# A change to a kernel

A Trainium2 kernel in raw Bass. Each change is traced through the code before it is run; then its result is given, and at the end why.

## The inputs

From the reference program:

~~~python
kernel_name = 'mk_seq_preln_d1_jaxref_r4_d07f15'
_drawn_inputs = setup_inputs
def setup_inputs(seed: int=0):
    np.random.seed(seed)
    _w = jnp.asarray
    def _L0_attn_setup():
        import jax, jax.numpy as jnp
        import numpy as np
        D_MODEL = 256
        NUM_HEADS = 16
        D_HEAD = 64
        N_CTX = 512
        BATCH = 2
        SEQ = 512
        NEG = 10000000000.0
        key = jax.random.key(seed)
        kx, kk, kq, kv, ko = jax.random.split(key, 5)
        s = 1.0 / np.sqrt(D_MODEL)
        x = jax.random.normal(kx, (BATCH, SEQ, D_MODEL), dtype=jnp.float32)
        W_K = jax.random.normal(kk, (NUM_HEADS, D_HEAD, D_MODEL), dtype=jnp.float32) * s
        W_Q = jax.random.normal(kq, (NUM_HEADS, D_HEAD, D_MODEL), dtype=jnp.float32) * s
        W_V = jax.random.normal(kv, (NUM_HEADS, D_HEAD, D_MODEL), dtype=jnp.float32) * s
        W_O = jax.random.normal(ko, (D_MODEL, D_HEAD * NUM_HEADS), dtype=jnp.float32) * s
        return {'x': x, 'W_K': W_K, 'W_Q': W_Q, 'W_V': W_V, 'W_O': W_O}
    _L0_attn_in = _L0_attn_setup()
    def _L0_ffn_setup():
        import jax, jax.numpy as jnp
        import numpy as np
        NUM_EXPERTS = 8
        TOP_K = 2
        D_MODEL = 256
        EXPERT_CAP = 128
        B, S = (4, 512)
        key = jax.random.key(seed)
        ks = jax.random.split(key, 4)
        scale = 1.0 / np.sqrt(D_MODEL)
        x = jax.random.normal(ks[0], (B, S, D_MODEL), dtype=jnp.float32)
        gate_w = jax.random.normal(ks[1], (D_MODEL, NUM_EXPERTS), dtype=jnp.float32) * scale
        w1 = jax.random.normal(ks[2], (NUM_EXPERTS, D_MODEL, EXPERT_CAP), dtype=jnp.float32) * scale
        b1 = jnp.zeros((NUM_EXPERTS, EXPERT_CAP), dtype=jnp.float32)
        w2 = jax.random.normal(ks[3], (NUM_EXPERTS, EXPERT_CAP, D_MODEL), dtype=jnp.float32) * (1.0 / np.sqrt(EXPERT_CAP))
        b2 = jnp.zeros((NUM_EXPERTS, D_MODEL), dtype=jnp.float32)
        return {'x': x, 'gate_w': gate_w, 'w1': w1, 'b1': b1, 'w2': w2, 'b2': b2}
    _L0_ffn_in = _L0_ffn_setup()
    _d = {'L0_attn_x': _L0_attn_in['x'], 'L0_attn_W_K': _L0_attn_in['W_K'], 'L0_attn_W_Q': _L0_attn_in['W_Q'], 'L0_attn_W_V': _L0_attn_in['W_V'], 'L0_attn_W_O': _L0_attn_in['W_O'], 'L0_ffn_gate_w': _L0_ffn_in['gate_w'], 'L0_ffn_w1': _L0_ffn_in['w1'], 'L0_ffn_b1': _L0_ffn_in['b1'], 'L0_ffn_w2': _L0_ffn_in['w2'], 'L0_ffn_b2': _L0_ffn_in['b2']}
    _x0 = _d['L0_attn_x']
    _d['L0_attn_x'] = jax.random.normal(jax.random.fold_in(jax.random.key(seed), 1), (8, 512, 256), dtype=_x0.dtype)
    del _x0
    return _d
def setup_inputs(seed=0):
    import zlib
    import numpy as np
    out = dict(_drawn_inputs(seed))
    spreads = {'L0_ffn_b1': (0.0, 0.1), 'L0_ffn_b2': (0.0, 0.1)}
    factors = {}
    for name, (base, spread) in spreads.items():
        noise = np.random.default_rng([zlib.crc32(name.encode()), seed]).standard_normal(out[name].shape)
        drawn = base * np.exp(spread * noise) if base else spread * noise
        out[name] = jnp.asarray(drawn.astype(out[name].dtype))
    for name, factor in factors.items():
        out[name] = (out[name] * factor).astype(out[name].dtype)
    return out
~~~

## The kernel

This version passes the check below. Parts that the changes do not touch are left out, as marked.

~~~python
from contextlib import ExitStack
import itertools
import concourse.bass as bass
from concourse import mybir
ALU = mybir.AluOpType
ACT = mybir.ActivationFunctionType
AX = mybir.AxisListType
F32 = mybir.dt.float32
F32R = mybir.dt.float32r
I32 = mybir.dt.int32
U32 = mybir.dt.uint32
P = 128
# ... lines 13 to 19 left out
def need(eng, sem, count):
    if count > 0:
        eng.wait_ge(sem, count)
def build_layer(nc, x, wq_t, wk_t, wv_t, wo_t, gate_w, w1, b1_t, w2, b2, out):
    NB, SEQ, D = x.shape
    F = wq_t.shape[1]
    NE, _, CAP = w1.shape
    DH = 64
    NH = F // DH
    NPAIR = NH // 2
    NT = SEQ // P
# ... lines 31 to 34 left out
    SW = P * NT * (NT + 1) // 2
    WSZ = NC * F
    NS = NSPARSE
    ND = NB - NS
# ... lines 39 to 41 left out
    PT_AT = {0: 0, 1: 512, 3: 896, 2: 1024}
# ... lines 43 to 83 left out
    def routed(r, part):
        count = sum(sum(STEPS[i < NS]) for i in range(r))
        return count + sum(STEPS[r < NS][:part + 1])
    GB = 2 * P
    REGION = NS * SEQ + GB
# ... lines 89 to 97 stand in the diff
    with ExitStack() as ctx:
        def sb(name, shape, dt=F32):
            return ctx.enter_context(nc.sbuf_tensor(name, shape, dt))
        def bank(name):
            return ctx.enter_context(nc.psum_tensor(name, [P, BANK], F32))
        def sem(name):
            return ctx.enter_context(nc.semaphore(name))
# ... lines 105 to 111 stand in the diff
        s_sb = sb("s_sb", [P, 2, SW])
        pt_sb = sb("pt_sb", [P, 2, 2, SW])
        zT = sb("zT", [P, 2, HALF, SEQ], F32R)
        mask = sb("mask", [P, SEQ])
        ident = sb("ident", [P, P])
        earlier = sb("earlier", [P, P], F32R)
# ... lines 118 to 123 left out
        euler = sb("euler", [P, 1])
        neg_max = sb("neg_max", [P, 2, NT])
# ... lines 126 to 132 stand in the diff
        mv_moe = sb("mv_moe", [P, NT, 2])
        mean_moe = sb("mean_moe", [P, NT])
# ... lines 135 to 137 left out
        before = sb("before", [P, NE, NE])
        logit = sb("logit", [P, NT, NE])
        lmax = sb("lmax", [P, NT])
        gate = sb("gate", [P, NT, NE])
# ... lines 142 to 148 stand in the diff
        tab_int = sb("tab_int", [P, 2 * NBLK + NE], I32)
        index = sb("index", [P, NT, 2], U32)
        def w_part(i, part):
            return w_split[:, (2 * i + part) * WSZ:(2 * i + part + 1) * WSZ]
        def w_quarter(i, part, a):
            return w_part(i, part)[:, a * SEQ:(a + 1) * SEQ]
        def w_half(i, half):
            return w_part(i, 0)[:, half * 2 * SEQ:(half + 1) * 2 * SEQ].rearrange("p (a n) -> p a n", a=2)
        wk, wq, wv = ([w_part(i, r).rearrange("p (c f) -> p c f", c=NC) for r in range(2)] for i in range(3))
        wo = [w_part(3, r).rearrange("p (g d) -> p g d", g=NG) for r in range(2)]
        w_raw = [buf[:, :, 0:WSZ // 2] for buf in (pt_sb[:, 0], pt_sb[:, 1], s_sb, pt_sb[:, 1])]
        w1s = [w_part(2, r).rearrange("p (e c h) -> p e c h", e=NE, c=NC) for r in range(2)]
        w2s = [w_part(1, r).rearrange("p (e d) -> p e d", e=NE) for r in range(2)]
# ... lines 162 to 170 stand in the diff
        w1_raw = w2_raw = v_sb[:, :, 0:SEQ]
        spare = xn[:, :, :].rearrange("p t d -> p (t d)")
        b2_raw = spare[:, 768:768 + D]
        h_sb = [s_sb[:, r, 0:SEQ] for r in range(2)]
# ... lines 175 to 177 left out
        xg = [xnT[:, 1, i // 2, i % 2, :].bitcast(F32) for i in range(NXG)]
        xgT = [s_sb[:, i, SEQ:2 * SEQ] for i in range(2)]
        hg_parts = [[q_stk[:, 1, i, r * GB:(r + 1) * GB] for r in range(2)] for i in range(2)]
        w1_now = [s_sb[:, i, 2 * SEQ:2 * SEQ + NC * CAP] for i in range(2)]
# ... lines 182 to 188 stand in the diff
               + [w_part(3, r).bitcast(F32) for r in range(2)])
# ... lines 190 to 214 left out
        yg_bank = pt_bank
# ... lines 216 to 233 left out
        z_ready, z_hi, z_lo = sem("z_ready"), sem("z_hi"), sem("z_lo")
# ... lines 235 to 238 left out
        d_scatter = sem("d_scatter")
# ... lines 240 to 245 stand in the diff
        d_xg = [sem(f"d_xg{i}") for i in range(NXG)]
        d_yg = [sem(f"d_yg{i}") for i in range(NYG)]
# ... lines 248 to 250 left out
        pad_set, route_set = sem("pad_route_set"), sem("route_set")
# ... lines 252 to 258 stand in the diff
        selT_made, selT_ready = sem("selT_made"), sem("selT_ready")
        GATES_BESIDE, COMPARE_BESIDE, SELECT_BESIDE, WEIGHTS_BESIDE = 1, 2, (3, 4), 8
        STATS_BESIDE, RSQRT_IN, NORM_IN, MXT_IN, LOGITS_BESIDE = (5, 6, 7), 5, (13, 14, 15, 16), (19, 21), 24
# ... lines 262 to 270 stand in the diff
        SENT_IN = {3: SENT[0:4], 4: SENT[4:6], 5: SENT[6:8]}
# ... lines 272 to 281 left out
        def x_tiles(b, t, n):
            return x_sb[:, (b * NT + t) * D:(b * NT + t + n) * D]
        block = ctx.enter_context(nc.Block())
        @block.sync
        def _(sp):
            sp.dma_start(x_tiles(0, 0, NT).rearrange("p (t d) -> p t d", t=NT),
                         x[0].rearrange("(t p) d -> p t d", p=P)).then_inc(d_x0, 16)
            weights = [w.rearrange("(c p) f -> p c f", p=P) for w in (wk_t, wq_t, wv_t)]
            for i in range(3):
                sp.dma_start(w_raw[i], weights[i]).then_inc(d_w[i], 16)
# ... lines 292 to 307 left out
            for e in (0, 4):
                first = weight_slot(e)
                sp.dma_start(b1_sb[:, first:first + 13:4].unsqueeze(2), b1_t[:, e:e + 4].unsqueeze(2),
                             allow_slow_non_contiguous=True)\
                  .then_inc(d_small, 16)
            sp.dma_start(gate_raw[:, :, :], gate_w.rearrange("(c p) e -> p c e", p=P)).then_inc(d_small, 16)
# ... lines 314 to 336 stand in the diff
                if pair > 2:
# ... lines 338 to 343 left out
            duplicate(NPAIR * NB - 5)
# ... lines 345 to 347 left out
            sp.wait_ge(z_ready, NPAIR * (NB - 1) + HALF)
# ... lines 349 to 357 left out
            def load_block(j):
                row = sp.value_load(tab_row[0:1, j:j + 1], min_val=0, max_val=NROWS - GB)
                need(sp, xgT_ready, j - NXG + 1)
                sp.dma_start(xg[j % NXG].rearrange("p (s d) -> p s d", s=2),
                             xs[bass.ds(row, GB), 0:D].rearrange("(p s) d -> p s d", s=2)).then_inc(d_xg[j % NXG], 16)
# ... lines 363 to 370 stand in the diff
                    sp.wait_ge(w2_lo, a + 1)
# ... lines 372 to 375 left out
            sp.wait_ge(d_pad, 16 * (2 * (NE - 1) + 2 * NE))
            sp.wait_ge(tab_step, TAB_ALL)
            sp.wait_ge(kq_ready, 2 * NPAIR * NB)
            for j in range(NXG):
                load_block(j)
            load_w1_again((0, 1))
            sp.wait_ge(zero_set, 1)
# ... lines 383 to 388 stand in the diff
                             b2s[1][32 * t:32 * t + NE, :].bitcast(F32)).then_inc(d_b2lo, 16)
            for j in range(NXG, NBLK):
                load_block(j)
            def store_result(b):
# ... lines 393 to 399 stand in the diff
                sp.wait_ge(d_yg[i], 32 * len(range(i, NBLK, NYG)))
# ... lines 401 to 407 stand in the diff
                if r == NS - 3:
                    sp.wait_ge(res_ready, 2)
                    store_result(NS)
            for u in range(2):
                sp.wait_ge(res_ready, 3 + u)
                sp.dma_start(out[NB - 1][u * 2 * P:(u + 1) * 2 * P, :].rearrange("(t p) d -> p t d", p=P),
                             x_tiles(NB - 1, 2 * u, 2).rearrange("p (t d) -> p t d", t=2)).then_inc(d_out, 16)
            sp.wait_ge(d_out, 16 * (NB + 1))
        @block.gpsimd
        def _(pool):
# ... lines 418 to 420 left out
            pool.memset(mask[:, :], 0.0).then_inc(const_set, 1)
# ... lines 422 to 424 left out
            pool.affine_select(out=ident[:, :], in_=ident[:, :], compare_op=ALU.not_equal, fill=1.0,
                               base=0, pattern=[[-1, P]], channel_multiplier=1).then_inc(const_set, 1)
            pool.affine_select(out=mask[:, SEQ - P:SEQ], in_=mask[:, SEQ - P:SEQ], compare_op=ALU.is_ge,
                               fill=-NEG, base=0, pattern=[[-1, P]], channel_multiplier=1).then_inc(const_set, 1)
            pool.affine_select(out=before[:, :, :], in_=before[:, :, :], compare_op=ALU.is_ge, fill=0.0,
                               base=-1, pattern=[[1, NE], [-1, NE]], channel_multiplier=0).then_inc(const_set, 1)
            pool.iota(free_route.bitcast(I32), [[P, 2 * (NE - 1)]], base=2 * NS * SEQ + NE * GB, channel_multiplier=1)                .then_inc(pad_set, 1)
            def rsqrt(b):
                pool.wait_ge(ln_step, 2 * b + 2)
                pool.tensor_scalar(var_eps[:, :], bn_mv[:, :, 1], EPS, None, ALU.add).then_inc(pool_step, 1)
                pool.wait_ge(pool_step, b + 1)
                pool.tensor_tensor(rstd[:, :], var_eps[:, :], minus_half[:, :], ALU.pow).then_inc(rstd_ready, 1)
            def rsqrt_moe(b):
                pool.wait_ge(ln_moe_step, 2 * b + 2)
                pool.tensor_scalar(var_moe[:, :], mv_moe[:, :, 1], EPS, None, ALU.add).then_inc(moe_pool_step, 1)
# ... lines 440 to 442 left out
            def shift(b):
                pool.wait_ge(rstd_moe_ready, b + 1)
                pool.wait_ge(ln_moe_step, 2 * b + 3)
                pool.tensor_tensor(shift_moe[:, :], mean_moe[:, :], rstd_moe[:, :], ALU.mult).then_inc(shift_ready, 1)
# ... lines 447 to 453 left out
            def beats(r):
# ... lines 455 to 461 left out
                pool.tensor_tensor(rank_a, read_a, read_b, ALU.add).then_inc(route_step, 1)
            def weight_lo(i):
                pool.wait_ge(w_hi, i + 1)
                pool.tensor_tensor(w_part(i, 1).rearrange("p (c f) -> p c f", c=2), w_raw[i],
                                   w_part(i, 0).rearrange("p (c f) -> p c f", c=2).bitcast(F32), ALU.subtract)\
                    .then_inc(vo_lo, 1)
            def scatter(r, sent):
                if sent[0] == SENT[0]:
                    pool.wait_ge(route_step, routed(r, WEIGHTS))
# ... lines 471 to 477 stand in the diff
                                            xn[:, t, :], None).then_inc(d_scatter, 16)
            def w1_low(parts):
                for a in parts:
                    pool.wait_ge(moe_w_hi, a // 2 + 1)
                    pool.tensor_tensor(w_quarter(2, 1, a), w1_raw[:, a, :],
                                       w_quarter(2, 0, a).bitcast(F32), ALU.subtract).then_inc(w1_lo, 1)
            def w2_low(parts):
                for a in parts:
                    pool.wait_ge(moe_w_hi, a // 2 + 3)
                    pool.tensor_tensor(w_quarter(1, 1, a), w2_raw[:, a, :],
                                       w_quarter(1, 0, a).bitcast(F32), ALU.subtract).then_inc(w2_lo, 1)
# ... lines 489 to 518 left out
                        pool.memset(b2_raw, 0.0).then_inc(zero_set, 1)
            def block_scatter(j):
# ... lines 521 to 527 stand in the diff
            for j in range(NBLK):
                block_scatter(j)
# ... lines 530 to 533 left out
        def _(act):
            def weight_hi(src, dst, landed, count, done):
                act.wait_ge(landed, count)
                act.activation(dst, src, ACT.Copy).then_inc(done, 1)
            def attention_weight_hi(i, count=16):
                weight_hi(w_raw[i], w_part(i, 0).rearrange("p (c f) -> p c f", c=2), d_w[i], count, w_hi)
            def xnt_hi(unit, bank=aux_bank):
                act.wait_ge(aux_ready, aux_at[unit] + 1)
                act.activation(unit_parts(unit)[:, 0, unit[2], :], bank[:, :], ACT.Copy).then_inc(xn_hi, 1)
            def take_unit(unit, bank=aux_bank):
                kind, b, n = unit
                if kind in ("v0", "v1"):
                    half = 0 if kind == "v0" else 1
# ... lines 547 to 570 left out
            def pt_copy(head, unit):
# ... lines 572 to 574 left out
                at = PT_AT[tiles[0]]
# ... lines 576 to 580 left out
            def z_part(pair):
                act.wait_ge(z_ready, pair + 1)
                need(act, aux_ready, z_used(pair % NPAIR, pair // NPAIR))
                act.activation(zT[:, 0, pair % HALF, :], z_bank[:, :], ACT.Copy).then_inc(z_hi, 1)
            def gate_exp(r):
                act.wait_ge(route_step, routed(r, HEAD))
                act.activation(gate[:, :, :], logit[:, :, :], ACT.Exp).then_inc(route_exp, 1)
            def prepare_experts(b, h):
# ... lines 589 to 594 left out
                if b == NB - 1 and h in W1_HI_IN:
                    half = W1_HI_IN[h]
                    weight_hi(w1_raw[:, 2 * half:2 * half + 2, :], w_half(2, half), d_w1, 16 * NT, moe_w_hi)
                if b == NB - 1 and h in W2_HI_IN:
                    half = W2_HI_IN[h]
# ... lines 600 to 657 left out
            def hidden(j):
# ... lines 659 to 664 left out
                act.activation(hg_parts[j % 2][0], hg[j % 2], ACT.Copy).then_inc(hg_hi, 1)
# ... lines 666 to 671 left out
            act.wait_ge(tab_step, TAB_ALL)
# ... lines 673 to 678 left out
            def selT_copy(m):
                act.wait_ge(selT_made, m + 1)
                for t in range(NT):
                    act.activation(selT[m][32 * t:32 * t + 32, t * P:(t + 1) * P],
                                   selT_bank[32 * t:32 * t + 32, 0:P], ACT.Copy).then_inc(selT_ready, 1)
            def normalise_moe(t):
# ... lines 685 to 687 left out
                last = act.activation(xn[:, t, 0:D], x_tiles(NB - 1, t, 1), ACT.Identity,
                                      bias=shift_moe[:, t:t + 1], scale=rstd_moe[:, t:t + 1])
                if t == NT - 1:
                    last.then_inc(xm_ready, 1)
            for j in range(NBLK):
# ... lines 693 to 696 left out
                if j in SELT_ZERO_IN:
                    act.activation(selT[SELT_ZERO_IN.index(j)].rearrange("p (a n) -> p a n", a=2),
                                   mask[:, 0:SEQ // 2].unsqueeze(1).broadcast_to([P, 2, SEQ // 2]), ACT.Copy)
                if j == SELT_IN + 1:
                    selT_copy(0)
                if j in NORM_IN:
                    normalise_moe(NORM_IN.index(j))
                if j - 1 in MXT_IN:
# ... lines 705 to 710 stand in the diff
                    act.wait_ge(up_ready, n + 1)
                    need(act, h_lo_ready, n - 1)
                    act.activation(h_sb[e % 2], up_bank[n % 4][:, :], ACT.Gelu, bias=b1_sb[:, weight_slot(e):weight_slot(e) + 1])\
                       .then_inc(h_ready, 1)
# ... lines 715 to 720 stand in the diff
        def _(dve):
            def weight_lo(src, hi, dst, ready, count, done):
                dve.wait_ge(ready, count)
                dve.tensor_tensor(dst, src, hi.bitcast(F32), ALU.subtract).then_inc(done, 1)
            def stats(b):
                for t in range(NT):
                    last = dve.bn_stats(bn_parts[:, t, :], x_tiles(b, t, 1))
# ... lines 728 to 766 left out
            def xnt_lo(unit, bank=aux_bank):
                parts, u = unit_parts(unit), unit[2]
                dve.wait_ge(xn_hi, split_at[unit] + 1)
                dve.tensor_tensor(parts[:, 1, u, :], bank[:, :], parts[:, 0, u, :].bitcast(F32),
                                  ALU.subtract).then_inc(aux_free, 1)
# ... lines 772 to 808 left out
            def z_part(pair):
                dve.wait_ge(z_hi, pair + 1)
                dve.tensor_tensor(zT[:, 1, pair % HALF, :], z_bank[:, :], zT[:, 0, pair % HALF, :].bitcast(F32),
                                  ALU.subtract).then_inc(z_lo, 1)
# ... lines 813 to 819 left out
                def link(ins):
                    step[0] += 1
                    ins.then_inc(route_step, 1)
                    dve.wait_ge(route_step, step[0])
                return link
            tile_bc = [P, NT, NE]
            def take_logits(r):
                n = aux_at["logits", r, 0]
                dve.wait_ge(aux_ready, n + 1)
                parts = logit_part.rearrange("p (t r e) -> p t e r", t=NT, r=2)
                dve.tensor_reduce(logit[:, :, :], parts, AX.X, ALU.add).then_inc(aux_free, 1)
# ... lines 831 to 848 left out
            def select(r, part=None):
# ... lines 850 to 859 left out
                if r < NS:
# ... lines 861 to 863 left out
                    for t in range(1, NT):
                        link(dve.tensor_tensor(upto[:, t, :], upto[:, t - 1, :].bitcast(F32), chosen[:, t, :], ALU.add))
                else:
                    need(dve, selT_made, r - NS)
                    link(dve.tensor_scalar(sel_pad[:, :, 0:2 * NE].rearrange("p t (r e) -> p t r e", r=2),
                                           rank.unsqueeze(2).broadcast_to([P, NT, 2, NE]), 1.5, None, ALU.is_lt))
                    link(dve.tensor_scalar(sel_pad[:, :, 2 * NE:3 * NE], rank, 1.5, -KEEP_OUT, ALU.is_gt, ALU.mult))
            def token_weights(r):
# ... lines 872 to 878 stand in the diff
                dve.tensor_tensor(logit[:, :, :], place_part[:, 0:NT, :], base[:, :].unsqueeze(1).broadcast_to(tile_bc),
                                  ALU.add).then_inc(route_step, 1)
                dve.wait_ge(route_step, routed(r, SELECT) + 1)
                dve.tensor_tensor(base[:, :], base[:, :], place_part[:, NT, :], ALU.add).then_inc(aux_free, 1)
            def slots(r):
                link = linker(r, SLOTS, 1)
                at = logit[:, :, :]
# ... lines 886 to 891 left out
                link(dve.tensor_copy(index[:, :, :].rearrange("p t k -> p k t"), place[:, :, :]))
            def constants():
                dve.wait_ge(const_set, 11)
                dve.tensor_copy(counts[:, :], counts[:, :].bitcast(I32)).then_inc(helper_step, 1)
                dve.tensor_scalar(earlier[:, :], mask[:, SEQ - P:SEQ], 0.0, None, ALU.is_lt).then_inc(helper_step, 1)
                dve.tensor_scalar(ones[:, :], mask[:, 0:1], 0.0, None, ALU.is_equal).then_inc(helper_step, 1)
                dve.wait_ge(helper_step, 3)
# ... lines 899 to 905 stand in the diff
                    dve.wait_ge(tab_step, done[0])
                def room(at, *shape):
                    size = 1
                    for n in shape:
# ... lines 910 to 920 stand in the diff
                    link(dve.scalar_tensor_tensor(number, expert, -float(REGION), base[:, :], ALU.mult, ALU.add))
                    link(dve.tensor_scalar(limit, counts[:, 0:most], float(GB), None, ALU.mult))
                    link(dve.tensor_tensor(over, number.unsqueeze(2).broadcast_to([P, NE, most]),
                                           limit.unsqueeze(1).broadcast_to([P, NE, most]), ALU.is_gt))
                if part == 1:
                    link(dve.tensor_reduce(blocks, over, AX.X, ALU.add))
                    link(dve.tensor_tensor(ahead, before[:, :, :], blocks.unsqueeze(1).broadcast_to([P, NE, NE]), ALU.mult))
# ... lines 928 to 935 left out
                if part == 4:
                    link(dve.tensor_reduce(passed, past, AX.X, ALU.add))
                    link(dve.tensor_tensor(passed, block_no, passed, ALU.subtract))
                    link(dve.tensor_scalar(passed, passed, float(GB), None, ALU.mult))
                if part == 5:
                    link(dve.scalar_tensor_tensor(passed, owner, float(REGION), passed, ALU.mult, ALU.add))
                    link(dve.tensor_copy(tab_row, passed))
# ... lines 943 to 952 stand in the diff
            dve.wait_ge(d_x0, 16)
# ... lines 954 to 966 left out
            for b in range(NB):
                for h in range(NH):
# ... lines 969 to 990 left out
                    if h == PLACES_AT and 0 <= b - 2 < NS:
                        slots(b - 2)
                        if b - 2 == NS - 1:
                            dve.tensor_copy(tab_end, base[:, :]).then_inc(tab_step, 1)
# ... lines 995 to 1025 left out
            def xg_copy(j):
# ... lines 1027 to 1029 left out
                need(dve, hg_up, j - 1)
                dve.tensor_copy(xgT[j % 2], xgT_bank[j % 2][:, :]).then_inc(xgT_copied, 1)
            def hidden_lo(j):
                dve.wait_ge(hg_hi, j + 1)
                dve.tensor_tensor(hg_parts[j % 2][1], hg[j % 2], hg_parts[j % 2][0].bitcast(F32), ALU.subtract)\
                   .then_inc(hg_lo, 1)
# ... lines 1036 to 1053 stand in the diff
                    hidden_lo(j + 1)
                if j == 0:
# ... lines 1056 to 1064 left out
                if j in STATS_BESIDE:
                    stats_moe(NB - 1, STATS_BESIDE.index(j))
                if j == WEIGHTS_BESIDE:
                    token_weights(NS)
                if j - 1 in MXT_IN:
                    xnt_lo(("mxt", NB - 1, MXT_IN.index(j - 1)))
                if j == LOGITS_BESIDE + 1:
                    take_logits(NB - 1)
# ... lines 1073 to 1086 stand in the diff
                    dve.wait_ge(y_half, m + 1)
                else:
                    dve.wait_ge(y_ready, NE * (m + 1))
# ... lines 1090 to 1096 stand in the diff
                dve.wait_ge(h_hi_ready, n + 1)
                dve.tensor_tensor(h_lo[n % 2], h_sb[n % 2], h_hi[n % 2].bitcast(F32), ALU.subtract)\
# ... lines 1099 to 1113 left out
        def _(pe):
# ... lines 1115 to 1129 left out
            def v_product(unit, bank=aux_bank):
                kind, b, t = unit
                half = 0 if kind == "v0" else 1
# ... lines 1133 to 1142 left out
            def output_unit(unit, bank=aux_bank):
                kind, b, u = unit
                half = 0 if kind == "o0" else 1
                pe.wait_ge(z_lo, NPAIR * b + HALF * (half + 1))
# ... lines 1147 to 1165 left out
            def transposes(head, units):
                pe.wait_ge(p_ready, 2 * (head + 1))
                for unit in units:
                    n = 3 * head + unit
                    need(pe, pt_copied, n - 1)
                    at = 0
# ... lines 1172 to 1177 left out
            def head_outputs(pair, keys):
# ... lines 1179 to 1193 left out
                if keys[-1] == NT - 1:
                    last.then_inc(z_ready, 1)
            def logits(r):
                pe.wait_ge(gates_lo, 1)
                parts = unit_parts(("mxt", r))
# ... lines 1199 to 1280 left out
            def block_transposes(j):
                pe.wait_ge(d_xg[j % NXG], 32 * (j // NXG + 1))
# ... lines 1283 to 1288 left out
            def block_up(j):
# ... lines 1290 to 1292 left out
                for c in range(NC):
                    last = pe.matmul(hg_bank[j % 2], w1_now[j % 2][:, c * CAP:(c + 1) * CAP],
                                     xgT[j % 2][:, c * GB:(c + 1) * GB], start=(c == 0), stop=(c == NC - 1))
                last.then_inc(hg_up, 1)
            def block_down(j):
                expert = pe.value_load(tab_exp[0:1, j:j + 1], min_val=0, max_val=NE - 1)
                pe.wait_ge(hg_lo, j + 1)
# ... lines 1300 to 1309 stand in the diff
                pe.wait_ge(aux_free, aux_at["o1", NB - 1, 1] + 1 if m == 0 else aux_at["logits", NB - 1, 0] + 1)
                pe.transpose(selT_bank[:, 0:P], sel_pad[:, :, :].rearrange("p t e -> p (t e)"), ident[:, :])\
                  .then_inc(selT_made, 1)
            last_head, last_pair = NH * NB - 1, NPAIR * NB - 1
# ... lines 1314 to 1319 left out
            pe.wait_ge(kq_lo, 2 * NPAIR * NB)
# ... lines 1321 to 1324 left out
            pe.wait_ge(tab_step, TAB)
# ... lines 1326 to 1347 left out
            def up(n):
                m, e = n // NE, n % NE
                need(pe, h_ready, n - 3)
                if n == 1:
                    pe.wait_ge(yg_ready, NBLK)
# ... lines 1353 to 1374 left out
            pe.wait_ge(hg_ready, NBLK)
            pe.wait_ge(w1_lo, 4)
            pe.wait_ge(pick_ready, 1)
            pe.wait_ge(z_lo, NPAIR * NB)
# ... lines 1379 to 1415 left out
~~~

## The check

Each version is built for the chip and then run in the instruction-level simulator with its race detector on. The run must end, and the outputs must be finite and agree with the reference within bounds. A version can fail by a data race, a semaphore race, a deadlock, NaN or inf, wrong values, a read of memory that it has not written, or a refusal by the build. The simulator fills memory that was never written with NaN and refuses most reads of bytes that still belong to an earlier tile.

## Change 1, to the kernel above

~~~diff
--- before.py
+++ after.py
@@ -89,9 +89,9 @@
     NBLK = 2 * NS * SEQ // GB + NE - 1
     SPARE_ROWS = (NE - 1) * GB
     NROWS = NE * REGION + SPARE_ROWS
-    NXG, NYG, NROUTE, NGOT = 4, 10, 14, 5
-    TAB, TAB_ALL = 21, 24
-    xs = nc.dram_tensor("grouped_x", [NROWS, D + 2], F32, kind="Internal").ap()
+    NXG, NYG, NROUTE, NGOT = 4, 8, 14, 5
+    TAB, TAB_ALL = 18, 21
+    xs = nc.dram_tensor("grouped_x", [NROWS, D + 1], F32, kind="Internal").ap()
     ys = nc.dram_tensor("token_y", [2 * NS * SEQ + (2 * NE - 1) * GB, D], F32, kind="Internal").ap()
     def weight_slot(e):
         return 4 * e - (15 if e >= 4 else 0)
@@ -105,7 +105,7 @@
         x_sb = sb("x_sb", [P, NB * NT * D])
         w_split = sb("w_split", [P, 4 * 2 * WSZ], F32R)
         xnT = sb("xnT", [P, 2, 2, NC, SEQ], F32R)
-        xn = sb("xn", [P, NT, D + 2])
+        xn = sb("xn", [P, NT, D + 1])
         k_dup = sb("k_dup", [P, 2, 2, 2, SEQ], F32R)
         q_stk = sb("q_stk", [P, 2, 2, SEQ], F32R)
         v_sb = sb("v_sb", [P, NT, F])
@@ -126,7 +126,7 @@
         row_sum = sb("row_sum", [P, 2, NT])
         row_inv = sb("row_inv", [P, 2, NT])
         b1_sb = sb("b1_sb", [P, weight_slot(NE - 1) + 1])
-        route = sb("route", [P, NROUTE, 2, 2], U32)
+        route = sb("route", [P, NROUTE, 2], U32)
         gate_raw = sb("gate_raw", [P, NC, NE])
         gates_w = sb("gates_w", [P, NC, 2, NE], F32R)
         pick = sb("pick", [P, NE], F32R)
@@ -142,7 +142,7 @@
         gsum = sb("gsum", [P, NT])
         sel = sb("sel", [P, NT, NE], F32R)
         sel_pad = sb("sel_pad", [P, NT, 32])
-        tok_w = sb("tok_w", [P, ND, NT])
+        tok_w = sb("tok_w", [P, NB, NT])
         counts = sb("counts", [P, 33])
         base = sb("base", [P, NE])
         place = sb("place", [P, 2, NT])
@@ -162,9 +162,9 @@
         w1_both = w_split[:, 4 * WSZ:6 * WSZ].rearrange("p (r n) -> p r n", r=2)
         w2_both = w_split[:, 2 * WSZ:4 * WSZ].rearrange("p (r n) -> p r n", r=2)
         b2s = [w_part(0, 0)[:, r * D:(r + 1) * D] for r in range(2)]
+        b2_rows = pt_sb[:, 1, :, :].rearrange("p a n -> p (a n)")[:, 0:NE * D]
         selT = [w_part(0, 0)[:, 2 * D + r * SEQ:2 * D + (r + 1) * SEQ] for r in range(2)]
-        block_hot = earlier[:, 0:NBLK]
-        free_route = route[:, :, :, :].rearrange("p j s c -> p (j s c)")[:, 0:2 * (NE - 1)].bitcast(F32)
+        free_route = route[:, :, :].rearrange("p j s -> p (j s)")[:, 0:2 * (NE - 1)].bitcast(F32)
         pad_route = gate_raw[:, :, :].rearrange("p c e -> p (c e)")
         tab_slot = counts[:, 0:NBLK].bitcast(I32)
         tab_row, tab_exp, tab_end = (tab_int[:, i * NBLK:(i + 1) * NBLK if i < 2 else 2 * NBLK + NE] for i in range(3))
@@ -182,7 +182,8 @@
         done_pt = pt_sb[:, 0, :, :].rearrange("p a n -> p (a n)")
         hg = [done_pt[:, i * GB:(i + 1) * GB] for i in range(2)]
         yg = ([done_pt[:, 2 * GB + i * 2 * D:2 * GB + (i + 1) * 2 * D] for i in range(4)]
-              + [v_sb[:, t, SEQ:2 * SEQ] for t in range(NT)] + [pt_sb[:, 1, r, SEQ:2 * SEQ] for r in range(2)])
+              + [v_sb[:, t, SEQ:2 * SEQ] for t in range(NT)])
+        weighed = [done_pt[:, i * 4 * D:(i + 1) * 4 * D] for i in range(2)]
         v_flat = v_sb[:, :, :].rearrange("p t f -> p (t f)")
         got = ([v_sb[:, 2 * i:2 * i + 2, :].rearrange("p a n -> p (a n)") for i in range(2)]
                + [xnT[:, 1, :, :, :].rearrange("p r c n -> p (r c n)").bitcast(F32)]
@@ -240,6 +241,7 @@
         helper_step = sem("helper_step")
         tab_step = sem("tab_step")
         d_pad = sem("d_pad")
+        d_bias = sem("d_bias")
         gates_hi, gates_lo, pick_ready = sem("gates_hi"), sem("gates_lo"), sem("pick_ready")
         moe_w_hi, zero_set = sem("moe_w_hi"), sem("zero_set")
         w1_lo, w2_lo, b2_lo = sem("moe_w1_lo"), sem("moe_w2_lo"), sem("moe_b2_lo")
@@ -252,7 +254,7 @@
         hg_up, hg_ready, hg_hi, hg_lo = sem("hg_up"), sem("hg_ready"), sem("hg_hi"), sem("hg_lo")
         yg_down, yg_ready = sem("yg_down"), sem("yg_ready")
         d_got = [sem(f"d_got{i}") for i in range(NGOT)]
-        got_sum, got_used = sem("got_sum"), sem("got_used")
+        got_weighed, got_sum, got_added = sem("got_weighed"), sem("got_sum"), sem("got_added")
         up_ready, h_ready = sem("up_ready"), sem("h_ready")
         h_hi_ready, h_lo_ready = sem("h_hi_ready"), sem("h_lo_ready")
         y_ready, y_half, res_ready = sem("y_ready"), sem("y_half"), sem("res_ready")
@@ -262,9 +264,9 @@
         SELT_IN, SELT_ZERO_IN = 6, (2, 4)
         GATES_AT, SELECT_AT, SELT_AT = 0, 1, 3
         PIECES = [(r, half) for r in range(NS) for half in range(2)]
-        PIECES_AT = {6: 1, 7: 1, 8: 2, 9: 1, 10: 1, 11: 1, 12: 2, 13: 2, 14: 1}
+        PIECES_AT = {6: 1, 7: 1, 8: 2, 9: 1, 10: 1, 11: 1, 12: 2, 13: 1, 14: 1, 15: 1}
         FIRST_RESULT_AT = {10: (0, 1), 11: (2, 3)}
-        TABLES_IN = {6: (0, 1), 7: (2,), 8: (3, 4), 9: (5,), 10: (6, 7)}
+        TABLES_IN = {6: (0, 1), 7: (2,), 8: (3, 4), 9: (5,), 10: (6,)}
         W1_HI_IN, W2_HI_IN = {10: 0, 11: 1}, {13: 0, 14: 1}
         W1_LO_IN, W2_LO_IN = {11: (0, 1), 12: (2, 3)}, {13: (0, 1), 14: (2, 3)}
         SENT = [(t, k) for k in range(2) for t in range(NT)]
@@ -314,23 +316,23 @@
             def load_tokens(b):
                 sp.dma_start(x_tiles(b, 0, NT).rearrange("p (t d) -> p t d", t=NT),
                              x[b].rearrange("(t p) d -> p t d", p=P)).then_inc(d_x, 16)
-            zeros = mask[:, 0:D + 1]
+            zeros = mask[:, 0:D]
             def no_expert(i):
                 at = NE * REGION + i * GB
                 sp.wait_ge(pad_set, 1)
                 sp.wait_ge(const_set, 9)
-                sp.dma_start(xs[at:at + GB, 0:D + 1].rearrange("(s p) d -> p s d", p=P),
-                             zeros.unsqueeze(1).broadcast_to([P, 2, D + 1])).then_inc(d_pad, 16)
-                sp.dma_start(xs[at:at + GB, D + 1:D + 2].rearrange("(s p) d -> p s d", p=P),
+                sp.dma_start(xs[at:at + GB, 0:D].rearrange("(s p) d -> p s d", p=P),
+                             zeros.unsqueeze(1).broadcast_to([P, 2, D])).then_inc(d_pad, 16)
+                sp.dma_start(xs[at:at + GB, D:D + 1].rearrange("(s p) d -> p s d", p=P),
                              free_route[:, 2 * i:2 * i + 2].unsqueeze(2), allow_slow_non_contiguous=True).then_inc(d_pad, 16)
             def pad(experts):
                 sp.wait_ge(tab_step, 1)
                 sp.wait_ge(pad_set, 2)
                 for e in experts:
                     end = sp.value_load(tab_end[0:1, e:e + 1], min_val=e * REGION, max_val=e * REGION + NS * SEQ)
-                    sp.dma_start(xs[bass.ds(end, GB), 0:D + 1].rearrange("(s p) d -> p s d", p=P),
-                                 zeros.unsqueeze(1).broadcast_to([P, 2, D + 1])).then_inc(d_pad, 16)
-                    sp.dma_start(xs[bass.ds(end, GB), D + 1:D + 2].rearrange("(s p) d -> p s d", p=P),
+                    sp.dma_start(xs[bass.ds(end, GB), 0:D].rearrange("(s p) d -> p s d", p=P),
+                                 zeros.unsqueeze(1).broadcast_to([P, 2, D])).then_inc(d_pad, 16)
+                    sp.dma_start(xs[bass.ds(end, GB), D:D + 1].rearrange("(s p) d -> p s d", p=P),
                                  pad_route[:, 2 * e:2 * e + 2].unsqueeze(2),
                                  allow_slow_non_contiguous=True).then_inc(d_pad, 16)
             for pair in range(2, NPAIR * NB - 5):
@@ -363,8 +365,8 @@
                 if j >= NROUTE:
                     old = j - NROUTE
                     sp.wait_ge(d_yg[old % NYG], 32 * (old // NYG + 1))
-                sp.dma_start(route[:, j % NROUTE, :, :].bitcast(F32),
-                             xs[bass.ds(row, GB), D:D + 2].rearrange("(p s) d -> p s d", s=2),
+                sp.dma_start(route[:, j % NROUTE, :].bitcast(F32).unsqueeze(2),
+                             xs[bass.ds(row, GB), D:D + 1].rearrange("(p s) d -> p s d", s=2),
                              allow_slow_non_contiguous=True).then_inc(d_xg[j % NXG], 16)
             def load_w1_again(parts):
                 for a in parts:
@@ -383,6 +385,8 @@
             for t in range(NT):
                 sp.dma_start(b2_raw[32 * t:32 * t + NE, :], b2).then_inc(d_b2, 16)
             load_w1_again((2, 3))
+            sp.wait_ge(z_ready, NPAIR * NB)
+            sp.dma_start(b2_rows, b2.rearrange("e d -> (e d)").unsqueeze(0).broadcast_to([P, NE * D])).then_inc(d_bias, 16)
             sp.wait_ge(b2_lo, 1)
             for t in range(NT):
                 sp.dma_start(b2s[0][32 * t + NE:32 * t + 2 * NE, :].bitcast(F32),
@@ -393,7 +397,7 @@
                 sp.dma_start(out[b].rearrange("(t p) d -> p t d", p=P),
                              x_tiles(b, 0, NT).rearrange("p (t d) -> p t d", t=NT)).then_inc(d_out, 16)
             def load_results(r):
-                need(sp, got_used, r - NGOT + 1)
+                need(sp, got_added, 2 * (r - NGOT + 1))
                 sp.dma_start(got[r % NGOT], ys[r * 2 * SEQ:(r + 1) * 2 * SEQ, :].rearrange("(p n) d -> p (n d)", p=P))\
                   .then_inc(d_got[r % NGOT], 16)
             for i in range(NYG):
@@ -401,7 +405,7 @@
             for r in range(NGOT):
                 load_results(r)
             for r in range(NS):
-                sp.wait_ge(got_used, r + 1)
+                sp.wait_ge(got_added, 2 * r + 2)
                 if r + NGOT < NS:
                     load_results(r + NGOT)
                 store_result(r)
@@ -471,7 +475,7 @@
                 for t, k in sent:
                     if t == 0:
                         need(pool, d_scatter, 16 * NT * (2 * r + k))
-                        pool.iota(xn[:, :, D + 1:D + 2].bitcast(I32), [[1, NT], [0, 1]], base=r * 2 * SEQ + k * NT,
+                        pool.iota(xn[:, :, D:D + 1].bitcast(I32), [[1, NT], [0, 1]], base=r * 2 * SEQ + k * NT,
                                   channel_multiplier=2 * NT).then_inc(route_set, 1)
                         pool.wait_ge(route_set, 2 * r + k + 1)
                     pool.indirect_dma_start(xs, bass.IndirectOffsetOnAxis(ap=index[:, t, k:k + 1], axis=0),
@@ -521,7 +525,7 @@
                 pool.wait_ge(yg_ready, j + 1)
                 pool.wait_ge(d_xg[j % NXG], 32 * (j // NXG + 1))
                 for i in range(2):
-                    pool.indirect_dma_start(ys, bass.IndirectOffsetOnAxis(ap=route[:, j % NROUTE, i, 1:2], axis=0),
+                    pool.indirect_dma_start(ys, bass.IndirectOffsetOnAxis(ap=route[:, j % NROUTE, i:i + 1], axis=0),
                                             yg[j % NYG][:, i * D:(i + 1) * D], None).then_inc(d_yg[j % NYG], 16)
             pool.wait_ge(moe_w_hi, 5)
             pool.tensor_tensor(b2s[1], b2_raw, b2s[0].bitcast(F32), ALU.subtract).then_inc(b2_lo, 1)
@@ -705,6 +709,16 @@
                     xnt_hi(("mxt", NB - 1, MXT_IN.index(j - 1)))
             gate_exp(NB - 1)
             use_gelu()
+            def weigh(r, half):
+                act.wait_ge(d_got[r % NGOT], 16 * (r // NGOT + 1))
+                piece = PIECES.index((r, half))
+                need(act, got_added, piece - 1)
+                both = got[r % NGOT].rearrange("p (k t d) -> p k t d", k=2, t=NT)
+                to = weighed[piece % 2].rearrange("p (k t d) -> p k t d", k=2, t=2)
+                for t in (2 * half, 2 * half + 1):
+                    last = act.activation(to[:, :, t % 2, :], both[:, :, t, :], ACT.Copy, scale=tok_w[:, r, t:t + 1])
+                last.then_inc(got_weighed, 1)
+            pieces = iter(PIECES)
             for m in range(ND):
                 for e in range(NE):
                     n = m * NE + e
@@ -715,6 +729,8 @@
                     act.wait_ge(h_ready, n + 1)
                     need(act, y_ready, n - 1)
                     act.activation(h_hi[e % 2], h_sb[e % 2], ACT.Copy).then_inc(h_hi_ready, 1)
+                    for piece in itertools.islice(pieces, PIECES_AT.get(n, 0)):
+                        weigh(*piece)
                     if m == 0 and e == SELT_AT:
                         selT_copy(1)
         @block.vector
@@ -872,7 +888,7 @@
                 link = linker(r, WEIGHTS)
                 chosen = sel[:, :, :].bitcast(F32) if r < NS else sel_pad[:, :, 0:NE]
                 link(dve.tensor_tensor(gate[:, :, :], gate[:, :, :], chosen, ALU.mult))
-                link(dve.tensor_reduce(xn[:, :, D] if r < NS else tok_w[:, r - NS, :], gate[:, :, :], AX.X, ALU.add))
+                link(dve.tensor_reduce(tok_w[:, r, :], gate[:, :, :], AX.X, ALU.add))
             def take_places(r):
                 n = aux_at["places", r, 0]
                 dve.wait_ge(aux_ready, n + 1)
@@ -899,7 +915,7 @@
                 dve.tensor_scalar(base[:, :], counts[:, 0:NE], float(REGION), None, ALU.mult).then_inc(helper_step, 1)
                 dve.wait_ge(helper_step, 4)
             def block_tables(part):
-                done = [(1, 4, 7, 9, 11, 14, 18, TAB)[part]]
+                done = [(1, 4, 7, 9, 11, 14, TAB)[part]]
                 def link(ins):
                     done[0] += 1
                     ins.then_inc(tab_step, 1)
@@ -910,11 +926,11 @@
                         size *= n
                     space = spare[:, at:at + size]
                     return space if len(shape) == 1 else space.rearrange("p (a b) -> p a b", b=shape[1])
-                expert, block_no, channel = counts[:, 0:NE], counts[:, 0:NBLK], counts[:, 32:33]
+                expert, block_no = counts[:, 0:NE], counts[:, 0:NBLK]
                 most = NS * SEQ // GB
                 number, limit, blocks, first, end = (room(32 * i, n) for i, n in
                                                      enumerate((NE, most, NE, NE, NE)))
-                owner, passed, hot = room(160, NBLK), room(224, NBLK), room(288, 2)
+                owner, passed = room(160, NBLK), room(224, NBLK)
                 over, ahead, past = room(320, NE, most), room(448, NE, NE), room(512, NBLK, NE)
                 if part == 0:
                     dve.wait_ge(d_scatter, 16 * 2 * NT * NS)
@@ -943,10 +959,6 @@
                     link(dve.tensor_scalar(owner, owner, float(NE - 1), None, ALU.min))
                     link(dve.tensor_copy(tab_exp, owner))
                 if part == 6:
-                    link(dve.tensor_scalar(hot[:, 0:1], channel, float(NE), None, ALU.subtract))
-                    link(dve.tensor_scalar(past[:, :, 0], owner, channel, None, ALU.is_equal))
-                    link(dve.scalar_tensor_tensor(block_hot, owner, hot[:, 0:1], past[:, :, 0], ALU.is_equal, ALU.add))
-                if part == 7:
                     link(dve.tensor_scalar(past[:, :, 1], owner, 3.5, -15.0, ALU.is_gt, ALU.mult))
                     link(dve.scalar_tensor_tensor(passed, owner, 4.0, past[:, :, 1], ALU.mult, ALU.add))
                     link(dve.tensor_copy(tab_slot, passed))
@@ -1036,18 +1048,24 @@
             def block_output(j):
                 dve.wait_ge(yg_down, j + 1)
                 need(dve, d_yg[j % NYG], 32 * (j // NYG))
-                dve.wait_ge(d_xg[j % NXG], 32 * (j // NXG + 1))
-                weights = route[:, j % NROUTE, :, 0:1].bitcast(F32)
+                bias = b2_rows[:, bass.ds(experts[j] * D, D)].unsqueeze(1).broadcast_to([P, 2, D])
                 dve.tensor_tensor(yg[j % NYG].rearrange("p (s d) -> p s d", s=2),
-                                  yg_bank[j % 2][:, :].rearrange("p (s d) -> p s d", s=2),
-                                  weights.broadcast_to([P, 2, D]), ALU.mult).then_inc(yg_ready, 1)
+                                  yg_bank[j % 2][:, :].rearrange("p (s d) -> p s d", s=2), bias, ALU.add)\
+                   .then_inc(yg_ready, 1)
+            experts = []
+            def block_expert(j):
+                experts.append(dve.value_load(tab_exp[0:1, j:j + 1], min_val=0, max_val=NE - 1))
             last_pair = NPAIR * NB - 1
             z_part(last_pair - 1)
             xg_copy(0)
             xg_copy(1)
             z_part(last_pair)
             hidden_lo(0)
+            block_expert(0)
+            dve.wait_ge(d_bias, 16)
             for j in range(NBLK):
+                if j + 1 < NBLK:
+                    block_expert(j + 1)
                 if j + 2 < NBLK:
                     xg_copy(j + 2)
                 if j + 1 < NBLK:
@@ -1073,14 +1091,13 @@
                 if j == LOGITS_BESIDE + 2:
                     route_head(NB - 1)
             def combine(r, half):
-                dve.wait_ge(d_got[r % NGOT], 16 * (r // NGOT + 1))
-                first, second = (got[r % NGOT][:, (k * NT + 2 * half) * D:(k * NT + 2 * half + 2) * D] for k in range(2))
+                piece = PIECES.index((r, half))
+                dve.wait_ge(got_weighed, piece + 1)
+                first, second = (weighed[piece % 2][:, k * 2 * D:(k + 1) * 2 * D] for k in range(2))
                 tokens = x_tiles(r, 2 * half, 2)
                 dve.tensor_tensor(tokens, tokens, first, ALU.add).then_inc(got_sum, 1)
-                dve.wait_ge(got_sum, PIECES.index((r, half)) + 1)
-                last = dve.tensor_tensor(tokens, tokens, second, ALU.add)
-                if half == 1:
-                    last.then_inc(got_used, 1)
+                dve.wait_ge(got_sum, piece + 1)
+                dve.tensor_tensor(tokens, tokens, second, ALU.add).then_inc(got_added, 1)
             pieces = iter(PIECES)
             def result(m, tiles):
                 if tiles[0] == 0:
@@ -1090,7 +1107,7 @@
                 for t in tiles:
                     last = dve.scalar_tensor_tensor(
                         x_tiles(NS + m, t, 1), y_bank[m][t // 2][:, (t % 2) * D:(t % 2) * D + D],
-                        tok_w[:, m, t:t + 1], x_tiles(NS + m, t, 1), ALU.mult, ALU.add)
+                        tok_w[:, NS + m, t:t + 1], x_tiles(NS + m, t, 1), ALU.mult, ALU.add)
                     if t % 2 == 1:
                         last.then_inc(res_ready, 1)
             for n in range(ND * NE):
@@ -1300,10 +1317,10 @@
                 need(pe, yg_ready, j - 1)
                 for s in range(2):
                     y = yg_bank[j % 2][:, s * D:(s + 1) * D]
-                    pe.matmul(y, block_hot[:, j:j + 1].broadcast_to([P, P]), b2s[0], start=True, stop=False)
                     parts = [hg_parts[j % 2][r][:, s * P:(s + 1) * P] for r in range(2)]
                     for i, r in ((0, 0), (0, 1), (1, 0)):
-                        last = pe.matmul(y, parts[i], w2_both[:, r, bass.ds(expert * D, D)], start=False, stop=(i == 1))
+                        last = pe.matmul(y, parts[i], w2_both[:, r, bass.ds(expert * D, D)],
+                                         start=(i == 0 and r == 0), stop=(i == 1))
                 last.then_inc(yg_down, 1)
             def selT_unit(m):
                 pe.wait_ge(route_step, routed(NS + m, SELECT))
~~~

### Trace

1. Hunks in order.
   - Constants: NYG 10→8, TAB/TAB_ALL 21/24→18/21, `xs` D+2→D+1 columns.
   - `xn` width D+1; `route` [P,14,2]; `tok_w` [P,NB,NT].
   - New `b2_rows` on `pt_sb[:,1]`; `block_hot` gone; `free_route` reshaped.
   - `yg` loses two slots; new `weighed` on `done_pt`.
   - New semaphores `d_bias`, `got_weighed`, `got_added`; `got_used` gone.
   - `PIECES_AT`, `TABLES_IN` changed.
   - Pads and route loads use one column. SP adds a wait on `z_ready` and the `b2_rows` load. Result waits use `got_added`.
   - Pool iota and scatter offsets shift to column D.
   - ACT gains `weigh`. DVE writes `tok_w[:, r, :]`, drops three table links, adds bias in `block_output`, reads `experts` registers, and `combine` uses `weighed`.
   - PE drops the bias matmul and moves `start`.

2. Sizes. SW = 128·4·5/2 = 1280, so `done_pt` and the flat `pt_sb[:,1]` hold 2560 floats each. `counts` has 33 columns. NS = 6 fits 12 pieces: old `PIECES_AT` sums 1+1+2+1+1+1+2+2+1 = 12, new 1+1+2+1+1+1+2+1+1+1 = 12. NBLK = 24+7 = 31 and ND = 2, so n runs 0..15 and key 15 is reached.

3. Does `spare` still hold its rooms? `xn` flat is 4·257 = 1028. `past` ends at 512+31·8 = 760, and `b2_raw` spans 768..1024. Both fit.

4. Row format. The iota gives r·1024 + 8p + 4k + t in column D. `xn[:, t, :]` has 257 words, all written: the norm writes 0:D, the iota writes D after `need(pool, d_scatter, ...)`. Results read `"(p n) d -> p (n d)"`, n = 4k+t, matching `weigh`'s `"p (k t d)"`. Pads write columns 0:D, then D:D+1. The count stays two DMAs for each of 7+8 regions, which is `2 * (NE - 1) + 2 * NE` increments of 16.

5. Route slots. `route[:, j % NROUTE, :]` unsqueezed is [P,2,1], source (p s) [P,2,1]. Scatter uses `route[:, j % NROUTE, i:i + 1]`, [P,1], after `d_xg`. Slot reuse at j=14 waits d_yg[0] ≥ 32, j=30 (old=16) waits d_yg[0] ≥ 96. `free_route` uses 14 of 28 words, read by the pad DMAs, which the `d_pad` wait closes before `load_block(0)`.

6. Do two scatters in flight share a d_yg? Block j+8 reuses semaphore j%8. Block 8's `block_output` needs d_yg[0] ≥ 32 before `yg_ready` 9, and Pool issues only after that. The final waits use `len(range(i, NBLK, NYG))`, giving 128 for i=0..6 and 96 for i=7 (7,15,23). So the full count of each is met before the next generation.

7. Table counts. Parts start at 1,4,7,9,11,14 and TAB=18. Part 5 has four links, 15..18, covering `tab_row` and `tab_exp`. Part 6 has three, 19..21 = TAB_ALL. PE's `wait_ge(tab_step, TAB)` therefore covers `tab_exp`; SP's TAB_ALL covers everything. Part 6 writes `past[:, :, 1]` before reading it, and reads `owner` and `passed`, written in part 5 under the same rooms. `hot`, `channel` and `block_hot` have no printed reader left.

8. `b2_rows`: flat 0:2048 of `pt_sb[:,1]`. Who used those bytes before? Attention probabilities, by `pt_copy` and PE reads; the SP wait `z_ready, NPAIR * NB` follows the last PE read. `w_raw[1]` and `[3]` are early weights. Old slots 8 and 9 there are removed. `got` is fully named: two in `v_sb`, one in `xnT[:,1]`, two in `w_part(3)`; none in `pt_sb`. Lines 175 to 177 and 190 to 214 are left out, so a further alias (for `h_hi`, `h_lo`) cannot be excluded; nothing printed shows one. The DMA source broadcasts 2048 words to 128 partitions, legal for a source.

9. Can the SP wait close a cycle? Before it, SP has issued load_block 0..3. Last-pair work needs xg_copy 0 and 1 between DVE's two `z_part`s; their loads are already out. DVE waits `d_bias` only after `z_part(last_pair)` and `hidden_lo(0)`, neither of which needs block 4. The chain goes forward.

10. `block_expert`: DVE loads `tab_exp`, which DVE wrote with `link` waits, so the value is settled. It is loaded one block ahead, and 31 registers stay referenced in `experts`; PE and SP make the same kind of load but PE's name is rebound. How many stay allocated is not printed, and the Trainium skill does not say; a build risk only. `bias` is [P,2,D] from SBUF with `yg_bank` from PSUM: one PSUM tensor input, the allowed number.

11. PE flags. For each s: (0,0) starts, (0,1) accumulates, (1,0) stops. s=1's start clears bits in the bank of s=0, but that group is finished and data stay, so both halves are right. Bias enters once, before weighing; old was weight·(bias+y), new is the same.

12. `tok_w`: r<NS written by DVE long before; it reaches ACT through `route_step`, the scatters and `d_got`. Dense reads `tok_w[:, NS + m, ...]`, written as r = NS+m. Every slot has its own batch, so no reuse.

13. `weighed`: slots 0..1023 and 1024..2047 of `done_pt`, over `hg` (0..511) and `yg[0..2]` (512..2047). `weigh` first waits `d_got`, whose load follows all d_yg waits, hence every scatter read; `hg` reads precede them through `hg_lo` and `yg_down`. Shapes: ACT writes [P,2,D] with k stride 512, `combine` reads k·512..(k+1)·512. Scale is a [P,1] pointer, a form ACT takes.

14. Counts. Piece p overwrites p-2's slot after got_added ≥ p-1. At n=8 pieces 2 and 3: 3 needs got_added 2, done by n=7. At n=12, pieces 7 and 8: 8 needs 7, i.e. pieces 0..6, done by n=11. At n=15 piece 11 needs 10. Reload r=5 into `got[0]` needs got_added 2; SP issues it at r=0, before its res_ready wait. Piece 10's d_got[0] ≥ 32 follows. `store_result(r)` waits 2r+2, both second adds. DVE's loop around `combine` is partly left out; its `islice` position is not printed, but ACT's h_hi(n) needs only y_ready n-1, so neither order closes a cycle.

15. Weighing: no printed line gives a fault. The riskiest access is `b2_rows` over the probabilities, closed by `sp.wait_ge(z_ready, NPAIR * NB)` and `dve.wait_ge(d_bias, 16)`. What remains is an unseen alias and the held registers. The forecast is a pass.

Verdict before the run: it passes the check (chance of passing: 77 in 100).

### Result

The version passed the check. It also gave the right result on a Trainium2 chip.

## Why change 1 passed

A near version deadlocked:

~~~text
DeadlockException: Deadlock detected!
simulate(): machine quiescent with 12 timeline(s) still parked — deadlock:
  Core 0: ACT waits for SP, SP waits for PE, PE waits for ACT.
  Core 0: ACT is stuck at I-5306 (Activation, kernel.py:542): d_b2 (Sem110) is 0 and must be >= 64. SP I-610 (DMACopy, kernel.py:389) would add 16, but comes 1 instruction after I-608, where SP is stuck; 3 more instructions would add to it.
  Core 0: SP is stuck at I-608 (DMACopy, kernel.py:386): z_ready (Sem135) is 63 and must be >= 64. PE I-16723 (Matmult, kernel.py:1213) would add 1, but comes 10 instructions after I-16711, where PE is stuck.
[cut]
~~~

From that version to this one (the hunks that bear on the fault; 6 others are left out):

~~~diff
--- before.py
+++ after.py
@@ -383,10 +382,10 @@
                 load_block(j)
             load_w1_again((0, 1))
-            sp.wait_ge(z_ready, NPAIR * NB)
-            sp.dma_start(b2_rows, b2.rearrange("e d -> (e d)").unsqueeze(0).broadcast_to([P, NE * D])).then_inc(d_bias, 16)
             sp.wait_ge(zero_set, 1)
             for t in range(NT):
                 sp.dma_start(b2_raw[32 * t:32 * t + NE, :], b2).then_inc(d_b2, 16)
             load_w1_again((2, 3))
+            sp.wait_ge(z_ready, NPAIR * NB)
+            sp.dma_start(b2_rows, b2.rearrange("e d -> (e d)").unsqueeze(0).broadcast_to([P, NE * D])).then_inc(d_bias, 16)
             sp.wait_ge(b2_lo, 1)
             for t in range(NT):
~~~

The riskiest place is the new SP wait `sp.wait_ge(z_ready, NPAIR * NB)`, 8·8 = 64, which keeps the `b2_rows` DMA from overwriting the probabilities in `pt_sb[:, 1]`. SP takes its queue in order, so everything behind that wait is held until PE has finished the last pair. This version keeps it safe by position: the `b2_raw` DMAs that raise `d_b2`, and `load_w1_again((2, 3))`, stand before the wait.

The near version put the wait and the bias DMA in front of those loads. Its message shows the cycle: SP stuck at I-608 with `z_ready` 63 of 64, ACT stuck at I-5306 with `d_b2` 0 of 64 (four DMAs of 16, the first being SP I-610), and PE waiting for ACT at I-16711, ten instructions before the matmul that would add the 64th. Which PE wait that is, the cut message does not name.

The rule comes from the code and the message: an in-order queue must issue whatever other engines need to meet its wait before it waits. Six other hunks also differ between the versions and are not printed. The chip result is reported as right.

The trace in hindsight. Step 9 decided it and was incomplete: it asked whether the SP wait closes a cycle, but checked only `load_block` 0..3, DVE's copies and DVE's `d_bias` wait. It never followed ACT's `d_b2` wait, which the loads placed before the SP wait satisfy and which is the edge that deadlocked the near version. Step 14 is false in "h_hi(n) needs only y_ready n-1": the printed code also has `act.wait_ge(h_ready, n + 1)`, and the activation that raises `h_ready` waits on `up_ready` and `h_lo_ready`. Step 7 is false in saying that the `passed` which part 6 reads was written in part 5: part 6 writes `passed` itself before it copies it to `tab_slot`. The other numbers recount correctly, 12 pieces and 31 blocks among them. Steps 8, 10 and 14 rested partly on left-out lines; the pass settles the doubt about a `b2_rows` alias in the simulator and the doubt about held registers in the build.

To carry over. When a wait and a load are added to an in-order DMA queue, list every later DMA on that queue whose semaphore another engine needs before it can satisfy the wait, and check that each is issued ahead of it.
